# A change to a kernel

A Trainium2 kernel in Tile for eight cores. Each change is traced through the code before it is run; then its result is given, and at the end why.

## The inputs

From the reference program:

~~~python
kernel_name = 'mk_recurrent_d1_jaxref_r8_fec977'
~~~

The reference program's inputs, by name, type and shape, before any split over the cores:

~~~text
L0_attn_x: bfloat16 [1, 2048, 128]
L0_attn_Wq: bfloat16 [128, 128]
L0_attn_Wk: bfloat16 [128, 128]
L0_attn_Wv: bfloat16 [128, 128]
L0_attn_Wo: bfloat16 [128, 128]
L0_attn_gamma: bfloat16 [128]
L0_attn_beta: bfloat16 [128]
L0_ffn_ln1_w: bfloat16 [128]
L0_ffn_ln2_w: bfloat16 [128]
L0_ffn_Wq: bfloat16 [128, 128]
L0_ffn_bq: bfloat16 [128]
L0_ffn_Wk: bfloat16 [128, 32]
L0_ffn_bk: bfloat16 [32]
L0_ffn_Wv: bfloat16 [128, 32]
L0_ffn_bv: bfloat16 [32]
L0_ffn_qn_w: bfloat16 [8]
L0_ffn_kn_w: bfloat16 [8]
L0_ffn_Wg: bfloat16 [8, 8]
L0_ffn_bg: bfloat16 [8]
L0_ffn_Wo: bfloat16 [128, 128]
L0_ffn_bo: bfloat16 [128]
L0_ffn_Wr: bfloat16 [128, 8]
L0_ffn_br: bfloat16 [8]
L0_ffn_W1: bfloat16 [8, 128, 512]
L0_ffn_b1: bfloat16 [8, 512]
L0_ffn_W2: bfloat16 [8, 256, 128]
L0_ffn_b2: bfloat16 [8, 128]
~~~

## The kernel

This version passes the check below. Parts that the changes do not touch are left out, as marked.

~~~python
import numpy as np
import ml_dtypes
import concourse.bass as bass
from concourse import mybir
from contextlib import ExitStack
F32 = mybir.dt.float32
BF16 = mybir.dt.bfloat16
I32 = mybir.dt.int32
U32 = mybir.dt.uint32
ALU = mybir.AluOpType
ACTF = mybir.ActivationFunctionType
AX = mybir.AxisListType
ET = mybir.EngineType
SC = float(1.0 / np.sqrt(8.0))
BIG = 3.0e38
GUARD = 60.0
VORD = [0, 1, 15, 2, 14, 3, 13, 4, 12, 5, 11, 6, 10, 7, 9, 8]
VPOS = {kt: i for i, kt in enumerate(VORD)}
NA = 4
def input_shard_spec():
    return {}
def _tables():
    p = np.arange(128)
    r = p % 32
    cm = np.zeros((128, 8), np.float32)
    cm[:, 0] = r // 8 == 0
    cm[:, 1] = r // 8 == 1
    cm[:, 2] = (r == 16) | (r == 17)
    iota8 = np.broadcast_to(np.arange(8, dtype=np.float32), (128, 8))
    bones = (p[:, None] // 8 == p[None, :] // 8).astype(np.float32) * (r[:, None] < 16)
    hm16 = (p[:, None] // 8 == np.arange(16)[None, :]).astype(np.float32)
    ident = np.eye(128, dtype=np.float32)
    cf = np.concatenate([cm, iota8, hm16, ident], 1).astype(np.float32)
    inv = 1.0 / 10000.0 ** (np.arange(0, 8, 2, dtype=np.float32) / 8)
    t = np.arange(2048, dtype=np.float32)
    fr = np.outer(t, inv.astype(np.float32)).astype(np.float32)
    cos, sin = np.cos(fr).astype(np.float32), np.sin(fr).astype(np.float32)
    cos8 = np.concatenate([cos, cos], 1)
    sin8 = np.concatenate([-sin, sin], 1)
    rep = (p[None, :] % 8 == np.arange(8)[:, None]).astype(np.float32)
    pc = np.zeros((8, 128, 84), np.float32)
    for c in range(8):
        for e in range(2):
            tt = 8 * (128 * e + p) + c
            pc[c, :, 8 * e : 8 * e + 8] = cos8[tt]
            pc[c, :, 16 + 8 * e : 24 + 8 * e] = sin8[tt]
            tt = 256 * c + 128 * e + p
            pc[c, :, 48 + 8 * e : 56 + 8 * e] = cos8[tt]
            pc[c, :, 64 + 8 * e : 72 + 8 * e] = sin8[tt]
        pc[c, :, 80] = c
        pc[c, :, 32:48] = p[:, None] <= 8 * np.arange(16)[None, :] + c
    return cf, ident, rep, pc, bones
def _pack(units):
    full = [b for u in units for b in u if b["w"] * b["U"] == 512]
    half = [b for u in units for b in u if b["w"] * b["U"] == 256]
    ch = []
    rest = {0: 0, 1: 4, 2: 2}[len(full) % 3]
    while len(full) > rest:
        ch.append(full[:3])
        full = full[3:]
    while full:
        ch.append(full[:2] + half[:1])
        full, half = full[2:], half[1:]
    while half:
        n = 3 if len(half) == 3 else 2
        ch.append(half[:n])
        half = half[n:]
    return ch
def _paired(nk, t0, q0, U):
    W = 16 * nk
    units = []
    for k in range(nk // 2 + 1):
        w = W if 2 * k < nk else W // 2
        pieces = [(t0 + k, q0 + 16 * k, W - 16 * k, 0, True)]
        if 0 < 2 * k < nk:
            pieces.append((t0 + nk - k, q0 + W - 16 * k, 16 * k, W - 16 * k, True))
        units.append([dict(u=(t0, k), g=g, U=U, w=w, pieces=pieces) for g in range(4)])
    return units
def seg_chunks(kind):
    if kind == "A":
        return _pack(_paired(16, 0, 0, 2))
    if kind == "F0":
        return _pack(_paired(8, 0, 0, 4))
    units = [[dict(u=(0, k), g=g, U=4, w=128, pieces=[(k, 128, 128, 0, False)]) for g in range(4)] for k in range(8)]
    return _pack(units + _paired(8, 8, 128, 4))
class _Streamed:
    def __init__(self, eng):
        self.eng, self.cols = eng, 0.0
    def matmul(self, out, lhsT, rhs, **kw):
        n = 1
        for d in out.shape[1:]:
            n *= int(d)
        self.cols += n * int(lhsT.shape[0]) / 128 * (0.25 if "tile_position" in kw else 1.0)
        return self.eng.matmul(out, lhsT, rhs, **kw)
    def transpose(self, out, in_, ident):
        self.cols += int(in_.shape[0])
        return self.eng.transpose(out, in_, ident)
def kernel(tc, ins, outs):
    nc = tc.nc
    out = outs[0]
    cf_np, id_np, rep_np, pc_np, bones_np = _tables()
    bf = ml_dtypes.bfloat16
    cf_d = nc.inline_tensor(cf_np, name="cf_tab")
    id_d = nc.inline_tensor(id_np.astype(bf), name="id_tab")
    rep_d = nc.inline_tensor(rep_np.astype(bf), name="rep_tab")
    bones_d = nc.inline_tensor(bones_np.astype(bf), name="bones_tab")
    pc_d = nc.inline_tensor(pc_np, name="pc_tab")
    I = lambda n: ins["L0_" + n]
    x2 = I("attn_x")[:, :, :].rearrange("o t d -> (o t) d")
    V, S, G, PE = nc.vector, nc.scalar, nc.gpsimd, _Streamed(nc.tensor)
    with ExitStack() as st:
        cp = st.enter_context(tc.sbuf_pool(name="cp", bufs=1))
        wp = st.enter_context(tc.sbuf_pool(name="wp", bufs=2))
        pp = st.enter_context(tc.sbuf_pool(name="pp", bufs=7))
        sp = st.enter_context(tc.psum_pool(name="sp", bufs=2))
        mp = st.enter_context(tc.psum_pool(name="mp", bufs=1))
        ap_ = st.enter_context(tc.psum_pool(name="accp", bufs=1))
        st.enter_context(tc.manual_schedule(engines={ET.PE, ET.Activation, ET.DVE, ET.Pool}))
        T = lambda shape, dt, name: cp.tile(shape, dt, name=name)
        pid = nc.sync.partition_id()
        xk = T([128, 2, 128], BF16, "xk")
        xc = x2.rearrange("(c e p) d -> c p e d", c=8, p=128)
        nc.sync.dma_start(out=xk[:], in_=xc[bass.ds(pid, 1)].rearrange("o p e d -> (o p) e d"))
        xl = T([128, 2, 128], BF16, "xl")
        x8 = x2.rearrange("(e p c) d -> c p e d", c=8, p=128)
        nc.sync.dma_start(out=xl[:], in_=x8[bass.ds(pid, 1)].rearrange("o p e d -> (o p) e d"))
        pc = T([128, 84], F32, "pc")
        nc.sync.dma_start(out=pc[:], in_=pc_d[bass.ds(pid, 1)].rearrange("o p f -> (o p) f"))
        def ld(q, shape, dt, name, src):
            t = T(shape, dt, name)
            q.dma_start(out=t[:], in_=src)
            return t
        idb = ld(S, [128, 128], BF16, "idb", id_d[:, :])
        wk_ = ld(S, [128, 128], BF16, "wk_", I("attn_Wk")[:, :])
        wq_ = ld(S, [128, 128], BF16, "wq_", I("attn_Wq")[:, :])
# ... lines 136 to 141 left out
        wv_ = ld(nc.sync, [128, 128], BF16, "wv_", I("attn_Wv")[:, :])
        ln1 = ld(G, [128, 1], BF16, "ln1", I("ffn_ln1_w")[:].unsqueeze(1))
        bqkv = T([128, 192], BF16, "bqkv")
        G.dma_start(out=bqkv[:, 0:128], in_=I("ffn_bq")[:].partition_broadcast(128))
        G.dma_start(out=bqkv[:, 128:160], in_=I("ffn_bk")[:].partition_broadcast(128))
        G.dma_start(out=bqkv[:, 160:192], in_=I("ffn_bv")[:].partition_broadcast(128))
# ... lines 148 to 165 left out
        VA = T([128, 16, 16, 9], BF16, "VA")
        VF = T([128, 16, 4, 9], BF16, "VF")
# ... lines 168 to 175 left out
            def __init__(self, x, nm):
                self.x = x
                self.mv = T([128, 2, 2], F32, "mv" + nm)
                self.rs = T([128, 2], F32, "rs" + nm)
                self.r1 = T([128, 2], F32, "r1" + nm)
                self.o = T([128, 2, 128], BF16, "xn" + nm)
                self.st6 = T([128, 2, 6], F32, "st6" + nm)
                self.l5 = T([128, 2], F32, "l5" + nm)
                self.l6 = T([128, 2], F32, "l6" + nm)
            def stats(self):
                for e in range(2):
                    V.bn_stats(self.st6[:, e, :], self.x[:, e, :])
                for e in range(2):
                    V.bn_aggr(self.mv[:, e, :], self.st6[:, e, :])
            def rstd(self):
                S.activation(self.l5[:], self.mv[:, :, 1], ACTF.Ln, bias=eps5)
                S.activation(self.l6[:], self.mv[:, :, 1], ACTF.Ln, bias=eps11, scale=1.0 + 1e-6)
                S.activation(self.rs[:], self.l5[:], ACTF.Exp, scale=-0.5)
            def norm(self):
                for e in range(2):
                    V.tensor_scalar(
                        self.o[:, e, :], self.x[:, e, :], self.mv[:, e, 0:1], self.rs[:, e : e + 1],
                        ALU.subtract, ALU.mult,
                    )
                V.tensor_tensor(self.l5[:], self.l5[:], self.l6[:], ALU.subtract)
            def rms(self):
                S.activation(self.r1[:], self.l5[:], ACTF.Exp, scale=0.5)
        lk, lq = LN(xk, "k"), LN(xl, "q")
        mvl, rsl = lq.mv, lq.rs
        ps0 = sp.tile([128, 3, 512], F32, name="ps0", tag="s")
        ps1 = sp.tile([128, 3, 512], F32, name="ps1", tag="s")
        psF = mp.tile([128, 2, 192], F32, name="psF", tag="m")
        psKQ = ap_.tile([128, 512], F32, name="psKQ", tag="acc")
        def warm(n, o, fresh=True):
            for _ in range(n):
                PE.matmul(o, zb[:, 0:128], zb[:], start=fresh, stop=fresh, skip_group_check=not fresh)
        psK, psQ = ps0[:, 1, 0:256], ps0[:, 2, 0:256]
        wps = ps0[:, 0, :].bitcast(BF16)
# ... lines 214 to 219 left out
        QA = T([128, 2, 2, 256], BF16, "QA")
# ... lines 221 to 226 left out
        QF = T([128, 4, 256], BF16, "QF")
# ... lines 228 to 231 left out
        ALLG = [list(range(8))]
        flat = lambda t, p: t[:, p].rearrange("c g x -> c (g x)")
        G.memset(K1L[:, 256:260], 0.0)
        warm(4, ps1[:, 1, :])
        PE.transpose(wps[:, 0:128], wk_[:], idb[:])
        PE.transpose(wps[:, 128:256], wq_[:], idb[:])
        S.copy(wkT[:, :, :, 0:16], wps[:, 0:128].rearrange("c (g p x) -> c p g x", g=4, p=2))
        S.copy(wqT[:, :, :, 0:16], wps[:, 128:256].rearrange("c (g p x) -> c p g x", g=4, p=2))
# ... lines 240 to 246 left out
        for e in range(2):
            PE.transpose(pt[:, 128 * e : 128 * e + 128], lk.o[:, e, :], idb[:])
        V.tensor_copy(xnTk[:], pt[:, 0:256])
        PE.matmul(psK, flat(wkT, 0), xnTk[:], start=True, stop=True)
# ... lines 251 to 253 left out
        for e in range(2):
            PE.transpose(pt[:, 256 + 128 * e : 384 + 128 * e], lq.o[:, e, :], idb[:])
        S.copy(xnTq[:], pt[:, 256:512])
        V.tensor_scalar(wfs[:], wf[:], ln1[:], None, ALU.mult)
# ... lines 258 to 266 left out
        def gather(i, dst, src):
            cc.remote_dma_broadcast_einops(dst[:], src[:], remote_sem=cc.sems[i], repeat="R p f -> S p R f")
            cc.wait_inc(cc.sems[i], 16, acquire=[dst[:]])
        gather(0, K0G, K0L)
        gather(1, xnG, xnTk)
        for e in range(2):
            PE.matmul(psF[:, e, 0:128], xnTq[:, 128 * e : 128 * e + 128], wfs[:, 0:128], start=True, stop=True)
        PE.transpose(pwv, wv_[:], idb[:])
        S.copy(wvT[:].rearrange("p (h d) -> p h d", d=8), pwv.rearrange("p (d h) -> p h d", h=16))
        PE.matmul(psKQ[:, 0:256], flat(wkT, 1), xnTk[:], start=True, stop=True)
# ... lines 277 to 281 left out
        def proj(r1, cols):
            for e in range(2):
                V.scalar_tensor_tensor(
                    qkv[:, e, cols], psF[:, e, cols], r1[:, e : e + 1], bqkv[:, cols], ALU.mult, ALU.add
                )
        class Rope:
            def __init__(self, lo, hi, co):
                H = (hi - lo) // 8
                self.n = n = 2 * H * 8
                self.t1 = T([128, n], F32, f"rt1{lo}")
                self.t2 = T([128, n], F32, f"rt2{lo}")
                self.ms = T([128, 2 * H], F32, f"ms{lo}")
                self.sv = qkv[:, :, lo:hi].rearrange("p e (h d) -> p e h d", d=8)
                self.v4 = lambda t: t[:].rearrange("p (e h d) -> p e h d", e=2, d=8)
                bc = lambda a: a.rearrange("p (e d) -> p e d", e=2).unsqueeze(2).to_broadcast([128, 2, H, 8])
                self.cb, self.sb = bc(pc[:, co : co + 16]), bc(pc[:, co + 16 : co + 32])
            def rot_a(self, eng):
                t1, t2, sv, sb = self.v4(self.t1), self.v4(self.t2), self.sv, self.sb
                eng.tensor_tensor(t2[:, :, :, 0:4], sv[:, :, :, 4:8], sb[:, :, :, 0:4], ALU.mult)
                eng.tensor_tensor(t2[:, :, :, 4:8], sv[:, :, :, 0:4], sb[:, :, :, 4:8], ALU.mult)
                V.tensor_tensor(t1, sv, self.cb, ALU.mult)
            def rot_b(self, w=None):
                V.tensor_tensor(self.t1[:], self.t1[:], self.t2[:], ALU.add)
                V.tensor_tensor(self.t2[:], self.t1[:], self.t1[:], ALU.mult)
                if w is not None:
                    t1f = self.t1[:].rearrange("p (a d) -> p a d", d=8)
                    G.tensor_tensor(t1f, t1f, w[:].unsqueeze(1).to_broadcast([128, self.n // 8, 8]), ALU.mult)
                V.tensor_reduce(self.ms[:], self.t2[:].rearrange("p (a d) -> p a d", d=8), AX.X, ALU.add)
            def rms(self):
                S.activation(self.ms[:], self.ms[:], ACTF.Ln, bias=eps6, scale=0.125)
                S.activation(self.ms[:], self.ms[:], ACTF.Exp, scale=-0.5)
                return self.v4(self.t1), self.ms[:].rearrange("p (e h) -> p e h", e=2)
# ... lines 314 to 322 left out
        rq.rot_a(G)
        V.tensor_tensor(ktok[:, :, :, 0:8], k1, kms.unsqueeze(3).to_broadcast([128, 2, 4, 8]), ALU.mult)
        def q_tok():
            q1, qms = rq.v4(rq.t1), rq.ms[:].rearrange("p (e h) -> p e h", e=2)
            for e in range(2):
                V.tensor_tensor(
                    qtok[:, e, :, :, 0:8].rearrange("p j g d -> p g j d"),
                    q1[:, e].rearrange("p (g j) d -> p g j d", g=4),
                    qms[:, e].rearrange("p (g j) -> p g j", g=4).unsqueeze(3).to_broadcast([128, 4, 4, 8]),
                    ALU.mult,
                )
        def f_k():
            ps = mp.tile([128, 256], BF16, name="pkf", tag="m")
            for e in range(2):
                PE.transpose(ps[:, 128 * e : 128 * e + 128], ktok[:, e].rearrange("p g x -> p (g x)"), idb[:])
            V.tensor_copy(kfl[:], ps[:])
            gather(2, kfG, kfl)
        def f_q():
            ps = mp.tile([128, 4, 256], BF16, name="pqf", tag="m")
            for j in range(4):
                for e in range(2):
                    PE.transpose(ps[:, j, 128 * e : 128 * e + 128], qtok[:, e, j].rearrange("p g x -> p (g x)"), idb[:])
            V.tensor_copy(QF[:], ps[:])
        def f_v(half):
            ps = mp.tile([128, 8, 128], BF16, name="pvf", tag="m")
            for i in range(8):
                kt = 8 * half + i
                PE.transpose(ps[:, i, :], kfG[:, kt // 2, 128 * (kt % 2) : 128 * (kt % 2) + 128], idb[:])
            V.tensor_copy(
                VF[:, 8 * half : 8 * half + 8], ps[:].rearrange("p k (g x) -> p k g x", g=4)[:, :, :, 8:17]
            )
        def a_v(b, pool=mp, tag="m"):
            ps = pool.tile([128, 4, 128], F32, name="pva", tag=tag)
            for i in range(4):
                kt = VORD[4 * b + i]
                PE.matmul(ps[:, i, :], xnG[:, kt // 2, 128 * (kt % 2) : 128 * (kt % 2) + 128], wvT[:], start=True, stop=True)
            V.tensor_copy(VA[:, 4 * b : 4 * b + 4, :, 0:8], ps[:].rearrange("p k (h d) -> p k h d", d=8))
        col = lambda n, name: ld(nc.sync, [128, 1], BF16, name, I(n)[:].unsqueeze(1))
        bones = ld(nc.sync, [128, 128], BF16, "bones", bones_d[:, :])
        wo_ = ld(nc.sync, [128, 128], BF16, "wo_", I("attn_Wo")[:, :])
# ... lines 363 to 367 left out
        nc.sync.dma_start(out=wg9[:, 0:8], in_=I("ffn_Wg")[:, :])
        nc.sync.dma_start(out=wg9[:, 8:9], in_=I("ffn_bg")[:].unsqueeze(1))
        wof = ld(nc.sync, [128, 128], BF16, "wof", I("ffn_Wo")[:, :])
        wr = ld(nc.sync, [128, 8], BF16, "wr", I("ffn_Wr")[:, :])
# ... lines 372 to 377 left out
        def big_loads():
            G.tensor_copy(w1[0:1, 0, 0:1], kfG[0:1, 7, 0:1])
            G.tensor_copy(w2[0:1, :, 0, 0], kfG[0:1, 7, 0:2])
            nc.sync.dma_start(out=w1[:], in_=I("ffn_W1")[:, :, :].rearrange("e d f -> d e f"))
            for c in range(2):
                nc.sync.dma_start(
                    out=w2[:, c], in_=I("ffn_W2")[:, 128 * c : 128 * c + 128, :].rearrange("e p d -> p e d")
                )
# ... lines 386 to 391 left out
        def prep_a():
            ps = mp.tile([128, 128], BF16, name="pwo", tag="m")
            PE.transpose(ps[:], wo_[:], idb[:])
            woS = T([128, 128], BF16, "woS")
            woT = T([128, 128], BF16, "woT")
            V.tensor_scalar(woS[:], ps[:], gam[:], None, ALU.mult)
            V.tensor_copy(woT[:], ps[:])
            betb = T([128, 128], BF16, "betb")
            G.tensor_copy(betb[:], bet[:].to_broadcast([128, 128]))
            def more():
                ps2 = mp.tile([128, 2, 128], F32, name="pwc", tag="m")
                PE.matmul(ps2[:, 0, :], onesm[:], woS[:], start=True, stop=True)
                PE.matmul(ps2[:, 1, :], betb[:], woT[:], start=True, stop=True)
                V.tensor_tensor(woC[:], woS[:], ps2[:, 0, :], ALU.subtract)
                V.tensor_copy(bW[:], ps2[:, 1, :])
            return more
        def prep_f():
            pg = mp.tile([128, 9], F32, name="pg", tag="m")
# ... lines 410 to 413 left out
            G.tensor_tensor(
                bd[:], wgr[:, 0:8].unsqueeze(1).to_broadcast([128, 16, 8]),
                hm16.unsqueeze(2).to_broadcast([128, 16, 8]), ALU.mult,
            )
            G.tensor_scalar(wrs[:], wr[:], ln2[:], None, ALU.mult)
            for e in range(2):
                G.tensor_scalar(xnb[:, e, :], xl[:, e, :], mvl[:, e, 0:1], rsl[:, e : e + 1], ALU.subtract, ALU.mult)
            G.tensor_tensor(xnb[:], xnb[:], bo[:].unsqueeze(1).to_broadcast([128, 2, 128]), ALU.add)
        OA = T([128, 2, 128], BF16, "OA")
        OF = T([128, 2, 128], F32, "OF")
        accA = T([128, 512], F32, "accA")
        chA, chF = seg_chunks("A"), [seg_chunks("F0"), seg_chunks("F1")]
        segs = [("A", 0, chA[:NA]), ("F", 0, chF[0]), ("F", 1, chF[1]), ("A", 0, chA[NA:]), ("A", 1, chA)]
        items = [(si, ch) for si, (_, _, chs) in enumerate(segs) for ch in chs]
        NI = len(items)
        seg0 = [sum(len(c) for _, _, c in segs[:i]) for i in range(len(segs) + 1)]
        Pt, pst = {}, {}
        def poff(ch, b):
            return sum(x["U"] * x["w"] for x in ch[:b])
        def scores(idx, lead=0):
            si, ch = items[idx]
            br_, p, _ = segs[si]
            if br_ == "A":
                kG, Q = (K0G if p == 0 else K1G), QA[:, p]
            else:
                kG, Q = kfG, QF[:]
            pst[idx] = ps = sp.tile([128, 3, 512], F32, name="ps", tag="s")
            warm(lead, ps[:, 0, :])
            todo = []
            for b, bk in enumerate(ch):
                rows = slice(32 * bk["g"], 32 * bk["g"] + 32)
                U, w = bk["U"], bk["w"]
                pv = ps[:, b, 0 : U * w].rearrange("p (u c) -> p u c", u=U)
                for i, (kt, q0, n, off, _) in enumerate(bk["pieces"]):
                    todo.append((i, pv[:, :, off : off + n], rows, kt, q0, n))
            for _, o, rows, kt, q0, n in sorted(todo, key=lambda x: x[0]):
# ... lines 450 to 453 left out
        def expo(idx):
            si, ch = items[idx]
            ps = pst.pop(idx)
            Pt[idx] = P = pp.tile([128, 1536], BF16, name="P", tag="P")
            tot = poff(ch, len(ch))
            if all(bk["U"] * bk["w"] == 256 for bk in ch):
                iv, ov = ps[:, 0 : len(ch), 0:256], P[:, 0:tot].rearrange("p (b c) -> p b c", c=256)
            else:
                iv, ov = ps[:].rearrange("p b c -> p (b c)")[:, 0:tot], P[:, 0:tot]
            S.activation(ov, iv, ACTF.Exp, scale=SC)
        def masks(idx):
            ch = items[idx][1]
            P = Pt[idx]
            b0 = 0
            while b0 < len(ch):
                b1_ = b0
                while b1_ < len(ch) and ch[b1_]["u"] == ch[b0]["u"]:
                    b1_ += 1
                bk = ch[b0]
                nu = (b1_ - b0) * bk["U"]
                v = P[:, poff(ch, b0) : poff(ch, b1_)].rearrange("p (u c) -> p u c", c=bk["w"])
                for _, _, _, off, diag in bk["pieces"]:
                    if diag:
                        vv = v[:, :, off : off + 16]
                        V.scalar_tensor_tensor(
                            vv, vv, BIG, mask[:].unsqueeze(1).to_broadcast([128, nu, 16]), ALU.min, ALU.mult
                        )
                b0 = b1_
        units = []
        for si, (_, _, chs) in enumerate(segs):
            by = {}
            for ci, ch in enumerate(chs):
                for b, bk in enumerate(ch):
                    by.setdefault(bk["u"], []).append((seg0[si] + ci, b))
            for k in sorted(by, key=lambda x: max(by[x])):
                units.append((max(t[0] for t in by[k]), si, by[k]))
        acc_of = {}
        def av(ui):
            _, si, blocks = units[ui]
            br_, p, _ = segs[si]
            if si not in acc_of:
                acc_of[si] = ap_.tile([128, 512], F32, name="acc", tag="acc")
                PE.matmul(acc_of[si][:], zb[:, 0:128], zb[:], start=True, stop=False, skip_group_check=True)
            a2 = acc_of[si][:].rearrange("p (u c) -> p u c", u=2 if br_ == "A" else 4)
            qb = 0 if br_ == "A" else 128 * p
            last = ui + 1 == len(units) or units[ui + 1][1] != si
            work = []
            for it, b in blocks:
                ch = items[it][1]
                bk = ch[b]
                g, U, w = bk["g"], bk["U"], bk["w"]
                o = poff(ch, b)
                pv = Pt[it][:, o : o + U * w].rearrange("p (u c) -> p u c", u=U)
                for i, (kt, q0, n, off, _) in enumerate(bk["pieces"]):
                    v = pv[:, :, off : off + n]
                    dst = a2[32 * g : 32 * g + 9, :, q0 - qb : q0 - qb + n]
                    if br_ == "F":
                        work.append((i, 0, dst, VF[:, kt, g, :], v, g))
                    else:
                        for u in range(2):
                            lhs = VA[:, VPOS[kt], 4 * g + 2 * p + u, :]
                            work.append((i, u, dst[:, u], lhs, v[:, u], g))
            work.sort(key=lambda x: (x[0], x[1]))
            for i, (_, _, o, l, r, g) in enumerate(work):
                PE.matmul(
                    o, l, r, start=False, stop=last and i == len(work) - 1,
                    skip_group_check=True, tile_position=(0, 32 * g),
                )
        def finish(si):
            br_, p, _ = segs[si]
            acc = acc_of[si]
            if si == 0:
                V.tensor_copy(accA[:], acc[:])
                return []
            dt_, idn = (F32, idf) if br_ == "F" else (BF16, idb[:])
            ot = wp.tile([128, 512], dt_, name="ot" + br_, tag="ot" + br_)
            if si == 3:
                V.tensor_tensor(ot[:], acc[:], accA[:], ALU.add)
            elif si == 4:
                S.copy(ot[:, 0:256], acc[:, 0:256])
                V.tensor_copy(ot[:, 256:512], acc[:, 256:512])
            else:
                V.tensor_copy(ot[:], acc[:])
            def trans():
                po = mp.tile([128, 4, 4, 32], dt_, name="po", tag="m")
                for i in range(4):
                    PE.transpose(
                        po[:, i].rearrange("p g r -> p (g r)"), ot[:, 128 * i : 128 * i + 128], idn,
                    )
                rc = wp.tile([128, 4, 4], F32, name="rc", tag="rc")
                V.reciprocal(rc[:], po[:, :, :, 8])
                if br_ == "A":
                    Ov = OA[:].rearrange("p e (g j d) -> p e g j d", g=4, d=8)
                    for jj in range(2):
                        V.tensor_tensor(
                            Ov[:, :, :, 2 * p + jj, :], po[:, 2 * jj : 2 * jj + 2, :, 0:8],
                            rc[:, 2 * jj : 2 * jj + 2].unsqueeze(3).to_broadcast([128, 2, 4, 8]), ALU.mult,
                        )
                else:
                    V.tensor_tensor(
                        OF[:, p].rearrange("p (g j d) -> p j g d", g=4, d=8), po[:, :, :, 0:8],
                        rc[:].unsqueeze(3).to_broadcast([128, 4, 4, 8]), ALU.mult,
                    )
            return [trans]
# ... lines 558 to 564 left out
        def guard_sqk():
            G.tensor_tensor(sqk[:, 0, :], K0L[:], K0L[:], ALU.mult)
            G.tensor_tensor(sqk[:, 1, :], K1L[:, 0:256], K1L[:, 0:256], ALU.mult)
        def guard_sqq():
            G.tensor_tensor(sqq[:], QA[:, :, 0, :], QA[:, :, 1, :], ALU.add)
            G.tensor_tensor(sqq[:], sqq[:], sqq[:], ALU.mult)
        def guard_k():
            ps = mp.tile([128, 2, 256], F32, name="pgk", tag="m")
            PE.matmul(ps[:].rearrange("p a b -> p (a b)"), bones[:], sqk[:].rearrange("p a b -> p (a b)"),
                      start=True, stop=True)
            V.tensor_reduce(kn2[:], ps[:], AX.X, ALU.max)
            V.tensor_copy(K1L[:, 256:258], kn2[:])
            gather(3, K1G, K1L)
            exch.close()
        def guard_q():
            ps = mp.tile([128, 2, 256], F32, name="pgq", tag="m")
            PE.matmul(ps[:].rearrange("p a b -> p (a b)"), bones[:], sqq[:].rearrange("p a b -> p (a b)"),
                      start=True, stop=True)
            V.tensor_reduce(qn2[:], ps[:], AX.X, ALU.max)
            G.memset(onec[:], 1.0)
        def guard_flag():
# ... lines 586 to 594 left out
            def total():
                ps = mp.tile([1, 4], F32, name="pfl", tag="m")
                PE.matmul(ps[:, 0:3], onec[:], viol[:], start=True, stop=True)
                fl = T([1, 1], F32, "fl")
                V.tensor_reduce(fl[:], ps[:, 0:3], AX.X, ALU.add)
                V.tensor_copy(flag[:], fl[:])
            return total
        def replay(c, ui):
# ... lines 603 to 611 left out
            KC = T([128, 4, 2048], BF16, "KC")
            QC = T([128, 8, 256], BF16, "QC")
            for i, kG in enumerate((K0G, K1G, kfG, kfG)):
                S.copy(KC[:, i, :].rearrange("p (r f) -> p r f", r=8), kG[:, :, 0:256])
            V.tensor_copy(QC[:, 0:4, :], QA[:].rearrange("p a b q -> p (a b) q"))
# ... lines 617 to 624 left out
            with tc.For_i(0, 8, 1) as it_:
                V.tensor_copy(Qi[:], QC[:, bass.ds(it_, 1), :].rearrange("p o f -> p (o f)"))
                S.copy(Ki[:], KC[:, bass.ds(it_ // 2, 1), :].rearrange("p o f -> p (o f)"))
                for e in range(2):
                    for g in range(4):
                        rows = slice(32 * g, 32 * g + 32)
                        for kb in range(2 * e + 2):
                            ps = mp.tile([128, 512], F32, name="pmx", tag="m")
                            diag = kb >= 2 * e
                            PE.matmul(
                                ps[:], Qi[rows, 128 * e : 128 * e + 128], Ki[rows, 512 * kb : 512 * kb + 512],
                                start=True, stop=not diag,
                            )
                            if diag:
                                PE.matmul(
                                    ps[:], idb[:], mmk[:, 512 * (kb - 2 * e) : 512 * (kb - 2 * e) + 512],
                                    start=False, stop=True,
                                )
# ... lines 643 to 647 left out
                ps = mp.tile([128, 256], BF16, name="pmt", tag="m")
                for e in range(2):
                    PE.transpose(ps[:, 128 * e : 128 * e + 128], mt[:, e].rearrange("p g x -> p (g x)"), idb[:])
                V.tensor_tensor(QC[:, bass.ds(it_, 1), :].rearrange("p o f -> p (o f)"), Qi[:], ps[:], ALU.add)
            V.tensor_copy(QA[:].rearrange("p a b q -> p (a b) q"), QC[:, 0:4, :])
            V.tensor_copy(QF[:], QC[:, 4:8, :])
            acc = acc_of[1]
            VC = T([128, 16, 4, 2, 9], BF16, "VC")
            V.memset(VC[:], 0.0)
            for kt in sorted({pc_[0] for ch in segs[0][2] for bk in ch for pc_ in bk["pieces"]}):
                V.tensor_copy(
                    VC[:, kt], VA[:, VPOS[kt]].rearrange("p (g j u) x -> p g j u x", g=4, j=2)[:, :, 0]
# ... lines 660 to 665 left out
            for br_ in "AF":
                nA = br_ == "A"
                nq, nu = (256, 2) if nA else (128, 4)
                PE.matmul(acc[:], zb[:, 0:128], zb[:], start=True, stop=False, skip_group_check=True)
                with tc.For_i(0, 16 if nA else 8, 1) as kt:
                    S.copy(Kt[:], KC[:, 0 if nA else 2, bass.ds(kt * 128, 128)])
                    if nA:
                        V.tensor_copy(Vt[:], VC[:, bass.ds(kt, 1)].rearrange("p o g u x -> p (o g) u x"))
                    else:
                        V.tensor_copy(Vt[:, :, 0, :], VF[:, bass.ds(kt, 1)].rearrange("p o g x -> p (o g) x"))
                    V.tensor_copy(tq[:], tcol[:, bass.ds(kt, 1)])
                    V.tensor_scalar(mk[:], qidx[:], tq[:], None, ALU.is_ge)
                    for g in range(4):
                        rows = slice(32 * g, 32 * g + 32)
                        ps = mp.tile([128, 512], F32, name="prq", tag="m")
                        PE.matmul(
                            ps[:].rearrange("p (u q) -> p u q", u=nu), Kt[rows, :],
                            QA[rows, 0, :, :] if nA else QF[rows, :, 0:128], start=True, stop=True,
                        )
                        S.activation(Pq[:], ps[:], ACTF.Exp, scale=SC)
                        pv = Pq[:].rearrange("p (u q) -> p u q", u=nu)
                        V.scalar_tensor_tensor(
                            pv, pv, BIG, mk[:, 0:nq].unsqueeze(1).to_broadcast([128, nu, nq]), ALU.min, ALU.mult
                        )
                        for u in range(2 if nA else 1):
                            sl = slice(256 * u, 256 * u + 256) if nA else slice(0, 512)
                            PE.matmul(
                                acc[32 * g : 32 * g + 9, sl], Vt[:, g, u, :], Pq[:, sl], start=False, stop=False,
# ... lines 694 to 697 left out
            def bank(idx, b, out_ap):
                bk = items[idx][1][b]
                rows = slice(32 * bk["g"], 32 * bk["g"] + 32)
                pv = out_ap.rearrange("p (u c) -> p u c", u=bk["U"])
                for kt, q0, n, off, _ in bk["pieces"]:
                    PE.matmul(
                        pv[:, :, off : off + n], kfG[rows, kt // 2, 128 * (kt % 2) : 128 * (kt % 2) + 128],
                        QF[rows, :, q0 : q0 + n], start=True, stop=True,
                    )
            for idx in range(seg0[2], c + 2):
                ch = items[idx][1]
                for b, bk in enumerate(ch):
                    w = bk["U"] * bk["w"]
                    ps = mp.tile([128, 512], F32, name="prp", tag="m")
                    bank(idx, b, ps[:, 0:w])
                    S.activation(Pt[idx][:, poff(ch, b) : poff(ch, b) + w], ps[:, 0:w], ACTF.Exp, scale=SC)
                if idx <= c:
                    masks(idx)
            for idx in sorted(pst):
                for b, bk in enumerate(items[idx][1]):
                    bank(idx, b, pst[idx][:, b, 0 : bk["U"] * bk["w"]])
        def guard(c, ui):
            f = nc.values_load(flag[0:1, 0:1])
            with tc.If(f > 0):
                replay(c, ui)
        g_sb = T([128, 2, 128], F32, "g_sb")
        xb = T([128, 2, 128], F32, "xb")
        def post(e):
            L = {}
            W = lambda shape, dt, name: wp.tile(shape, dt, name=name, tag=name)
            def gate_t():
                ps = mp.tile([128, 128], F32, name="pT", tag="m")
                PE.transpose(ps[:], OF[:, e, :], idf)
                L["oTb"] = oTb = W([128, 128], BF16, "oTb")
                L["oT"] = oT = W([128, 128], F32, "oT")
                V.tensor_copy(oTb[:], ps[:])
                V.tensor_copy(oT[:], ps[:])
            def gate():
                ps = mp.tile([128, 128], F32, name="pgt", tag="m")
                PE.matmul(ps[:], bd[:].rearrange("p h d -> p (h d)"), L["oTb"][:], start=True, stop=True)
                L["eg"] = eg = W([128, 128], F32, "eg")
                S.activation(eg[:], ps[:], ACTF.Exp, bias=nbg[:], scale=-1.0)
            def gate2():
                eg = L["eg"]
                V.tensor_scalar(eg[:], eg[:], 1.0, None, ALU.add)
                V.reciprocal(eg[:], eg[:])
                go = W([128, 128], F32, "go")
                V.tensor_tensor(go[:], L["oT"][:], eg[:], ALU.mult)
                L["gh"] = gh = W([128, 128], BF16, "gh")
                L["gl"] = gl = W([128, 128], BF16, "gl")
                V.tensor_copy(gh[:], go[:])
                V.tensor_tensor(gl[:], go[:], gh[:], ALU.subtract)
            def wo():
                ps = mp.tile([128, 128], F32, name="pw", tag="m")
                PE.matmul(ps[:], L["gh"][:], wof[:], start=True, stop=False)
                PE.matmul(ps[:], L["gl"][:], wof[:], start=False, stop=True)
                L["xr"] = xr = W([128, 128], F32, "xr")
                V.tensor_tensor(xr[:], ps[:], xnb[:, e, :], ALU.add)
                sq = W([128, 128], F32, "sq2")
                V.tensor_tensor(sq[:], xr[:], xr[:], ALU.mult)
                L["rs2"] = ms2 = W([128, 1], F32, "ms2")
                V.tensor_reduce(ms2[:], sq[:], AX.X, ALU.add)
            def wo2():
                ms2, xr = L["rs2"], L["xr"]
                S.activation(ms2[:], ms2[:], ACTF.Ln, bias=eps6, scale=1.0 / 128)
                S.activation(ms2[:], ms2[:], ACTF.Exp, scale=-0.5)
                L["h2b"] = h2b = W([128, 128], BF16, "h2b")
                G.tensor_scalar(h2b[:], xr[:], ms2[:], None, ALU.mult)
            def xr_t():
                ps = mp.tile([128, 128], F32, name="pxr", tag="m")
                PE.transpose(ps[:], L["xr"][:], idf)
                L["xrT"] = xrT = W([128, 128], F32, "xrT")
                V.tensor_copy(xrT[:], ps[:])
            def router():
                ps = mp.tile([128, 8], F32, name="plg", tag="m")
                PE.matmul(ps[:], L["xrT"][:], wrs[:], start=True, stop=True)
                lg = W([128, 8], F32, "lg")
                mx = W([128, 8], F32, "mx")
                mi = W([128, 8], U32, "mi")
                mf = W([128, 1], F32, "mf")
                L["oh"] = oh = W([128, 8], BF16, "oh")
                L["ohf"] = ohf = W([128, 8], F32, "ohf")
                V.scalar_tensor_tensor(lg[:], ps[:], L["rs2"][:], br[:], ALU.mult, ALU.add)
                V.max(mx[:], lg[:])
                V.max_index(mi[:], mx[:], lg[:])
                V.tensor_copy(mf[:], mi[:, 0:1])
                V.tensor_scalar(oh[:], iota8, mf[:], None, ALU.is_equal)
                V.tensor_scalar(ohf[:], iota8, mf[:], None, ALU.is_equal)
                L["D"] = D = W([128, 8, 128], BF16, "D")
                V.tensor_tensor(
                    D[:], idb[:].unsqueeze(1).to_broadcast([128, 8, 128]),
                    oh[:].unsqueeze(2).to_broadcast([128, 8, 128]), ALU.mult,
                )
                L["hm"] = W([128, 8, 128], BF16, "hm")
            def oh_t():
                ps = mp.tile([8, 128], BF16, name="poh", tag="m")
                PE.transpose(ps[:], L["oh"][:], idb[:])
                L["ohT"] = ohT = W([8, 128], BF16, "ohT")
                V.tensor_copy(ohT[:], ps[:])
            def hm(h):
                def f():
                    ps = mp.tile([128, 512], F32, name="phm", tag="m")
                    PE.matmul(
                        ps[:], L["h2b"][:], L["D"][:, 4 * h : 4 * h + 4, :].rearrange("p a b -> p (a b)"),
                        start=True, stop=True,
                    )
                    V.tensor_scalar(
                        L["hm"][:, 4 * h : 4 * h + 4, :].rearrange("p a b -> p (a b)"), ps[:], ln2[:], None, ALU.mult
                    )
                return f
            def u(exs):
                def f():
                    if exs[0] == 0:
                        L["pu"] = mp.tile([128, 512], F32, name="pu", tag="m")
                        PE.matmul(L["pu"][:], L["ohT"][:], b1[:], start=True, stop=False)
                    ps = L["pu"]
                    for ex in exs:
                        PE.matmul(ps[:], L["hm"][:, ex, :], w1[:, ex, :], start=False, stop=ex == 7)
                    if exs[-1] == 7:
                        e2 = W([128, 256], F32, "e2")
                        S.activation(e2[:], ps[:, 256:512], ACTF.Exp, scale=-1.0)
                        L["e2"] = e2
                return f
            def act2():
                e2 = L["e2"]
                V.tensor_scalar(e2[:], e2[:], 1.0, None, ALU.add)
                L["act"] = act = W([128, 256], BF16, "actt")
                V.reciprocal(e2[:], e2[:])
                V.tensor_tensor(act[:], L["pu"][:, 0:256], e2[:], ALU.mult)
            def act_t():
                pb = mp.tile([128, 512], F32, name="pat", tag="m")
                ps = pb[:, 0:128].bitcast(BF16)
                for c in range(2):
                    PE.transpose(ps[:, 128 * c : 128 * c + 128], L["act"][:, 128 * c : 128 * c + 128], idb[:])
                PE.matmul(pb[:, 128:256], L["ohT"][:], b2[:], start=True, stop=True)
                L["aT"] = aT = W([128, 256], BF16, "aT")
                V.tensor_copy(aT[:], ps)
                V.tensor_tensor(L["xr"][:], pb[:, 128:256], L["xr"][:], ALU.add)
            def y(h):
                def f():
                    ps = mp.tile([128, 4, 128], F32, name="py", tag="m")
                    for c in range(2):
                        PE.matmul(
                            ps[:].rearrange("p a b -> p (a b)"), L["aT"][:, 128 * c : 128 * c + 128],
                            w2[:, c, 4 * h : 4 * h + 4, :].rearrange("p a b -> p (a b)"), start=c == 0, stop=c == 1,
                        )
                    acc_ = [L["xr"]]
                    if h == 0:
                        L["yt"] = W([128, 128], F32, "yt")
                    acc_.append(L["yt"])
                    for i in range(4):
                        t, oh_ = acc_[i % 2], L["ohf"][:, 4 * h + i : 4 * h + i + 1]
                        if h == 0 and i == 1:
                            V.tensor_scalar(t[:], ps[:, i, :], oh_, None, ALU.mult)
                        else:
                            V.scalar_tensor_tensor(t[:], ps[:, i, :], oh_, t[:], ALU.mult, ALU.add)
                    if h == 1:
                        V.tensor_tensor(L["xr"][:], L["xr"][:], L["yt"][:], ALU.add)
                return f
            def silu1():
                S.activation(g_sb[:, e, :], L["xr"][:], ACTF.Exp, scale=-1.0)
            def silu2():
                z, g = L["xr"][:], g_sb[:, e, :]
                V.tensor_scalar(g, g, 1.0, None, ALU.add)
                V.reciprocal(g, g)
                V.tensor_tensor(g, z, g, ALU.mult)
                G.tensor_tensor(xb[:, e, :], g, bW[:], ALU.mult)
                G.tensor_tensor(xb[:, e, :], xb[:, e, :], xl[:, e, :], ALU.add)
            return [
                (2, gate_t), (3, gate), (4, gate2), (5, wo), (6, wo2), (6, xr_t), (7, router), (8, oh_t),
                (9, hm(0)), (10, hm(1)), (11, u([0, 1, 2])), (12, u([3, 4, 5])), (13, u([6, 7])),
                (14, act2), (16, act_t), (17, y(0)), (19 - e, y(1)), (20 - e, silu1), (21 - e, silu2),
            ]
        br_of = lambda si: segs[si][0]
        every = [T([128, 8, 128], BF16, f"every{e}") for e in range(2)]
        final = ExitStack()
        fin = []
        def open_final():
            fin.append(
                final.enter_context(
                    tc.collective(replica_groups=ALLG, shared_outs=[every[0][:], every[1][:]], sems=2)
                )
            )
        fill = {}
        add = lambda c, *fs: fill.setdefault(c, []).extend(fs)
        more = []
        add(0, f_q, guard_sqq)
        add(1, guard_k)
        add(2, lambda: f_v(0))
        add(3, lambda: f_v(1), big_loads)
        add(4, lambda: a_v(2))
        add(5, guard_q)
        add(6, prep_f)
        add(7, lambda: a_v(3))
        add(8, lambda: more.append(prep_a()))
        add(9, lambda: more[-1]())
        add(7, lambda: more.append(guard_flag()))
        add(10, lambda: more[0]())
        add(NA + 10, open_final)
        STREAM = 1600
        ui = 0
        lead = 2
        scores(0)
        scores(1)
        expo(0)
        guard_sqk()
        rq.rot_b(qkw)
        rq.rms()
        warm(2, mp.tile([128, 512], F32, name="wm", tag="m")[:])
        f_k()
        expo(1)
        warm(2, ap_.tile([128, 512], F32, name="wa", tag="acc")[:])
        a_v(0)
        a_v(1, ap_, "acc")
        q_tok()
        for c in range(NI + 1):
            PE.cols = 0.0 if lead == 0 else -512.0 * lead
            if c < NI:
                masks(c)
            if 0 < c < NI - 1:
                expo(c + 1)
            if c + 2 < NI:
                scores(c + 2, lead)
            for f in fill.get(c, []):
                f()
            while ui < len(units) and units[ui][0] <= c - 1:
                av(ui)
                si = units[ui][1]
                ui += 1
                if ui < len(units) and units[ui][1] != si:
                    if si == 1:
                        guard(c, ui)
                    for f in finish(si):
                        add(45 if si == 3 else c + 1, f)
                    if br_of(si) == "F":
                        for d, f in post(segs[si][1]):
                            add(c + 1 + d, f)
            lead = max(0, int((STREAM - PE.cols + 511) // 512))
            if ui < len(units) and units[ui][1] in acc_of:
                warm(lead, acc_of[units[ui][1]][:], fresh=False)
                lead = 0
        for c in sorted(fill):
            if c > NI:
                for f in fill[c]:
                    f()
        for f in finish(len(segs) - 1):
            f()
        st6a = wp.tile([128, 2, 6], F32, name="st6a", tag="st6")
        mva = T([128, 2, 2], F32, "mva")
        rsa = T([128, 2], F32, "rsa")
        res = [T([128, 128], BF16, f"res{e}") for e in range(2)]
        cf_ = fin[0]
        OT = T([128, 2, 128], BF16, "OT")
        tg = T([128, 2, 128], F32, "tg")
        pO = sp.tile([128, 3, 512], F32, name="pO", tag="s")
        pt = pO[:, 0, 0:128].bitcast(BF16).rearrange("p (e t) -> p e t", e=2)
        for e in range(2):
            PE.transpose(pt[:, e, :], OA[:, e, :], idb[:])
            S.copy(OT[:, e, :], pt[:, e, :])
            PE.matmul(pO[:, 1 + e, 0:128], OT[:, e, :], woC[:], start=True, stop=True)
            V.bn_stats(st6a[:, e, :], OA[:, e, :])
            V.bn_aggr(mva[:, e, :], st6a[:, e, :])
        S.activation(rsa[:], mva[:, :, 1], ACTF.Ln, bias=eps5)
        S.activation(rsa[:], rsa[:], ACTF.Exp, scale=-0.5)
        for e in range(2):
            V.scalar_tensor_tensor(
                tg[:, e, :], pO[:, 1 + e, 0:128], rsa[:, e : e + 1], g_sb[:, e, :], ALU.mult, ALU.mult
            )
            V.tensor_tensor(res[e][:], tg[:, e, :], xb[:, e, :], ALU.add)
        ov = out[:, :, :].rearrange("o (e p r) d -> e (o p) r d", e=2, p=128)
        for e in range(2):
            cf_.remote_dma_broadcast_einops(
                every[e][:], res[e][:], remote_sem=cf_.sems[e], repeat="R p f -> S p R f"
            )
        for e in range(2):
            cf_.wait_inc(cf_.sems[e], 16, acquire=[every[e][:]])
        final.close()
        for e in range(2):
            (nc.sync if e == 0 else nc.scalar).dma_start(out=ov[e], in_=every[e][:])
~~~

## The check

Each version is built for the chip and then run in the instruction-level simulator with its race detector on. The run must end, and the outputs must be finite and agree with the reference within bounds. A version can fail by a data race, a semaphore race, a deadlock, NaN or inf, wrong values, a read of memory that it has not written, or a refusal by the build. The simulator fills memory that was never written with NaN and refuses most reads of bytes that still belong to an earlier tile. Tile gives a tile its slot at its first write; tiles of one tag take their slots in the order in which the code first writes them, while other ready work may be reordered; a deadlock over slots is found when the kernel is built.

## Change 1, to the kernel above

~~~diff
--- before.py
+++ after.py
@@ -58,6 +58,10 @@
     while len(full) > rest:
         ch.append(full[:3])
         full = full[3:]
+    if not full and len(half) == 4 and len(ch) > 15:
+        full = ch.pop()
+        ch += [full[:1] + half[:1], full[1:2] + half[1:2], full[2:] + half[2:]]
+        full, half = [], []
     while full:
         ch.append(full[:2] + half[:1])
         full, half = full[2:], half[1:]
@@ -784,10 +788,11 @@
                 V.tensor_scalar(oh[:], iota8, mf[:], None, ALU.is_equal)
                 V.tensor_scalar(ohf[:], iota8, mf[:], None, ALU.is_equal)
                 L["D"] = D = W([128, 8, 128], BF16, "D")
-                V.tensor_tensor(
-                    D[:], idb[:].unsqueeze(1).to_broadcast([128, 8, 128]),
-                    oh[:].unsqueeze(2).to_broadcast([128, 8, 128]), ALU.mult,
-                )
+                for q, eng in enumerate((V, G)):
+                    eng.tensor_tensor(
+                        D[:, 4 * q : 4 * q + 4], idb[:].unsqueeze(1).to_broadcast([128, 4, 128]),
+                        oh[:, 4 * q : 4 * q + 4].unsqueeze(2).to_broadcast([128, 4, 128]), ALU.mult,
+                    )
                 L["hm"] = W([128, 8, 128], BF16, "hm")
             def oh_t():
                 ps = mp.tile([8, 128], BF16, name="poh", tag="m")
@@ -822,8 +827,11 @@
                 e2 = L["e2"]
                 V.tensor_scalar(e2[:], e2[:], 1.0, None, ALU.add)
                 L["act"] = act = W([128, 256], BF16, "actt")
-                V.reciprocal(e2[:], e2[:])
-                V.tensor_tensor(act[:], L["pu"][:, 0:256], e2[:], ALU.mult)
+                V.reciprocal(e2[:, 0:128], e2[:, 0:128])
+            def act3():
+                e2 = L["e2"]
+                V.reciprocal(e2[:, 128:256], e2[:, 128:256])
+                V.tensor_tensor(L["act"][:], L["pu"][:, 0:256], e2[:], ALU.mult)
             def act_t():
                 pb = mp.tile([128, 512], F32, name="pat", tag="m")
                 ps = pb[:, 0:128].bitcast(BF16)
@@ -863,10 +871,11 @@
                 V.tensor_tensor(g, z, g, ALU.mult)
                 G.tensor_tensor(xb[:, e, :], g, bW[:], ALU.mult)
                 G.tensor_tensor(xb[:, e, :], xb[:, e, :], xl[:, e, :], ALU.add)
+            late = 0 if e else 2
             return [
                 (2, gate_t), (3, gate), (4, gate2), (5, wo), (6, wo2), (6, xr_t), (7, router), (8, oh_t),
-                (9, hm(0)), (10, hm(1)), (11, u([0, 1, 2])), (12, u([3, 4, 5])), (13, u([6, 7])),
-                (14, act2), (16, act_t), (17, y(0)), (19 - e, y(1)), (20 - e, silu1), (21 - e, silu2),
+                (9, hm(0)), (10, hm(1)), (11, u([0, 1, 2, 3])), (12, u([4, 5, 6, 7])), (13, act2), (14, act3),
+                (15, act_t), (16, y(0)), (17 + late, y(1)), (18 + late, silu1), (19 + late, silu2),
             ]
         br_of = lambda si: segs[si][0]
         every = [T([128, 8, 128], BF16, f"every{e}") for e in range(2)]
@@ -928,7 +937,7 @@
                     if si == 1:
                         guard(c, ui)
                     for f in finish(si):
-                        add(45 if si == 3 else c + 1, f)
+                        add(44 if si == 3 else c + 1, f)
                     if br_of(si) == "F":
                         for d, f in post(segs[si][1]):
                             add(c + 1 + d, f)
~~~

### Trace

1. The diff, hunk by hunk.
- `_pack`: when `full` is empty, `half` holds four blocks and `len(ch) > 15`, the last chunk is popped and rebuilt as three chunks. This affects the bank layout of `sp` tiles (tag "s", 3 x 512 fp32) and the columns of `P`.
- `router`: `D` [128, 8, 128] BF16 is written as two halves, one on `V` and one on `G`.
- `act2` and `act3`: the reciprocal of `e2` is split by columns, and the product with `pu` moves to `act3`.
- The schedule in `post`: `u` takes four experts per call, and `act_t`, `y`, `silu1` and `silu2` move, with `late`. Tag "m" (one slot) is touched.
- `add(44 if si == 3 ...)`: the `trans` of segment 3 moves from 45 to 44, also on tag "m".

2. `_pack`, case "A". `_paired(16, 0, 0, 2)` has W = 256 and k = 0..8. Units k = 0..7 have w = 256, so w*U = 512, giving 32 full blocks; k = 8 gives 4 half blocks of 256. 32 % 3 = 2, so rest = 2 and ten chunks of three are made. `full` still has 2 blocks, so `if not full` is false. Then [f, f, h] and [h, h, h] follow, 12 chunks in all, unchanged.

3. Case "F0". W = 128 and U = 4: k = 0..3 give 16 full blocks and k = 4 gives 4 half blocks. 16 % 3 = 1, rest = 4, so `full` is non-empty and the branch is skipped. Four chunks of three, two of [f, f, h] and one [h, h] make 7.

4. Case "F1". Eight units of four full blocks (32), plus 16 full and 4 half from `_paired(8, 8, 128, 4)`: 48 full, 48 % 3 = 0, rest = 0. The loop makes 16 chunks, `full` is empty, `half` has 4 and 16 > 15, so the branch is taken. The popped chunk holds fulls 45, 46 and 47, which are u = (8, 3), g = 1, 2, 3. Added are [f45, h0], [f46, h1] and `full[2:] + half[2:]` = [f47, h2, h3]. That is 15 + 3 = 18 chunks. Before it was 16 + 2 = 18, so the count does not change. `seg0` = [0, 4, 11, 29, 37, 49] and NI = 49. The new chunks are items 26, 27 and 28.

5. Question: do the new shapes suit the readers of `ps`? `scores` places block b at `ps[:, b, 0 : U * w]`, always at the start of bank b. `expo` has two views. If all blocks are 256 it reads `ps[:, 0 : len(ch), 0:256]`; otherwise it reads `ps[:].rearrange("p b c -> p (b c)")[:, 0:tot]`, which is right only if every block but the last fills its bank.
- Items 26 and 27, [512, 256]: tot = 768. Flat 0..511 is bank 0 and 512..767 is the first half of bank 1. Both are written, and `poff` gives 0 and 512. These fit.
- Item 28, [512, 256, 256]: tot = 1024. `scores` targets flat 0..511, 512..767 and 1024..1279. `expo` reads flat 0..1023, so 768..1023 (bank 1, columns 256..511) is read and bank 2 is not read at all.

6. Does anything else write bank 1, columns 256..511 of that tile? `warm(lead, ps[:, 0, :])` reaches bank 0 only. The destination `pv = ps[:, b, 0 : U * w]...` for b = 1 stops at 256, and its pieces stay inside w: k = 4 of nk = 8 has W = 128 and w = 64, with one piece of W - 64 = 64 columns at off 0 (2k = 8 is not below 8, so the main piece is followed by the test `0 < 2 * k < nk`, false). So h2 fills 4 x 64 = 256 columns and no more. Lines 450 to 453 of `scores` are left out, but the destinations in `todo` are printed. `replay` runs only under a flag, at c = 11, over `range(seg0[2], c + 2)`, items 11 and 12, and over the tiles then in `pst`; item 28 is not among them.

7. The slot of item 28: tag "s" has two slots, so it takes over from item 26's tile, itself [512, 256]. The bytes at 768..1023 were last written by an older tile, item 24, three full blocks. The item 28 tile owns them but has never written them. `S.activation(ov, iv, ...)` at c = 27 (`expo(c + 1)`) therefore reads bytes that still belong to an earlier tile. This is unconditional. If it were allowed, `P` columns 768..1023, which `av` uses as h3, would hold another chunk's scores.

8. The `P` pool, 7 slots. At c = 29 units (8, 3) (items 25 to 28) and (8, 4) (items 26 to 28) are consumed, after `expo(30)` has been issued. Live tiles are 25..30, six. Unit (8, 2), fulls 40..43, lies in items 24 and 25 and was consumed at c = 26, so 24 is free. No slot deadlock at build arises.

9. `D` halves. `G.tensor_tensor` has SBUF operands only, which the Trainium skill's GPSIMD page allows. `oh` is written by `V` before it, and the two writes cover D[:, 0:4] and D[:, 4:8], disjoint. `hm(0)` and `hm(1)` read them through `L["D"]`, which Tile orders against both writers. Closed.

10. The one-slot tag "m". Segment 2 ends at c = 29, so `post(1)` entries start at 30 + d: `u` at 41 and 42, `act2` 43, `act3` 44, `act_t` 45. `pu` lives from 41 until `act3` at 44. Segment 3 ends at c = 37 and adds its `trans` to 44. Could `po` come before the last read of `pu`? `fill[44]` received `act3` at c = 29 and `trans` at c = 37, so `act3` is issued first and `po` follows. For e = 0, c = 11: `pu` lives 23..26, `act_t` 27, `y(0)` 28, `trans` of segment 2 at 30, `y(1)` 31. No other "m" tile lands inside.

11. `act3` reads `e2` after both half reciprocals, and it is the first writer of `act`, which `act_t` reads at the next step. `u([4, 5, 6, 7])` ends on 7, so `e2` is made and stop is set. `silu2` for e = 1 lands at 49, still inside `range(NI + 1)`. These close.

12. Weighing. The schedule edits hold in order and slots, and nothing found stops the build. The [512, 256, 256] chunk makes `expo(28)` read a quarter of a tile that nothing wrote under that tile, on every schedule. The wrong values it would also cause come later. The forecast is that the run is refused at that read of stale PSUM bytes.

Verdict before the run: it reads memory that it has not written, or goes out of bounds (chance of passing: 3 in 100).

### Result

The version read memory that it had not written, or went out of bounds.

~~~text
concourse.bass_interp.WorkerFailure: Worker process crashed during simulation: 1 (exit code 1), 2 (exit code 1), 3 (exit code 1), 4 (exit code 1), 5 (exit code 1), 6 (exit code 1), 7 (exit code 1), 8 (exit code 1)
Worker 1 raised RuntimeError: Attempt to read data for psum tensor ps_1219 (id: 101) accessed memory that's potentially conflicting with
- ps_1139 (line 444, id: 95)
(The other workers' errors are in this exception's `raised`, and on stderr.)
~~~

## Trying a fix

Steps 5 and 7 found this: `expo` reads item 28 (512, 256, 256) flat over 0..1023. In worker 1's message `ps_1219` (id 101) is that tile; the older `ps_1139` (id 95), written through the same tag at line 444, fits item 24. The halves must be read bank by bank.

~~~diff
--- before.py
+++ after.py
@@ -463,4 +463,7 @@
             if all(bk["U"] * bk["w"] == 256 for bk in ch):
                 iv, ov = ps[:, 0 : len(ch), 0:256], P[:, 0:tot].rearrange("p (b c) -> p b c", c=256)
+            elif len(ch) == 3 and ch[1]["U"] * ch[1]["w"] == 256:
+                S.activation(P[:, 0:512], ps[:, 0, :], ACTF.Exp, scale=SC)
+                iv, ov = ps[:, 1:3, 0:256], P[:, 512:tot].rearrange("p (b c) -> p b c", c=256)
             else:
                 iv, ov = ps[:].rearrange("p b c -> p (b c)")[:, 0:tot], P[:, 0:tot]
~~~

Item 28 now has bank 0 read whole and banks 1 and 2 read in columns 0..255, exactly what `scores` writes. The outputs fill `P` columns 0..511 and 512..1023, matching `poff`. Only this chunk takes the new branch, and the tile and slot counts stay. The one new instruction writes disjoint columns. The remaining risk is a second fault in the schedule edits, whose tag "m" lifetimes check out on the printed lines. Chance of passing: 91 in 100.

The patched version passed the check.

The run confirms that reading item 28 bank by bank ends the refusal and that the schedule edits pass beside it; no hunk was tested alone, and the patched version was not run on a chip. The patch cures the fault: h3's own scores now reach `P`. It keeps the change's packing and costs one more activation. Correction: "written through the same tag at line 444" should read made there, by `sp.tile`.

## Why change 1 failed

The rule comes from the code: the flat view of `expo` is right only if every block but the last fills its bank. In the passing kernel `_pack` put a half block after full ones only as the last block, and all-half chunks took the bank view. A chip would be harmed (not run): `av` would use exponentials of old scores as h3.

The trace in hindsight. Steps 4, 5 and 7 decided it: the [512, 256, 256] chunk against the flat view of `expo`. One figure in step 12 needs correcting: "a quarter of a tile that nothing wrote". The unwritten columns 768..1023 are 256 of the tile's 1536, one sixth; they are a quarter of the 1024 columns read. The counts hold on recount: 18 chunks, `seg0`, six live `P` tiles, and `act3` before `trans` in fill[44]. Step 6 rested partly on the left-out lines of `scores`; the message bears it out. The first result settles that the read is refused before any wrong value shows, and the patched version showed no second fault.

To carry over. When a change repacks blocks of unequal width into bank-aligned chunks, compare the writer's offsets with each reader's flattened range for every new chunk shape, above all one with a short block that is not last.
